# A change to a kernel

A Trainium2 kernel in Tile. Each change is traced through the code before it is run; then its result is given, and at the end why.

## The inputs

The reference program's inputs, by name, type and shape:

~~~text
x: float32 [4, 32, 128, 128]
L0_conv_norm1_w: float32 [1]
L0_conv_norm1_b: float32 [1]
L0_conv_Kcw: float32 [1, 32, 32, 17, 2]
L0_conv_Ksw: float32 [32, 1]
L0_conv_Qcw: float32 [1, 32, 32, 17, 2]
L0_conv_Qsw: float32 [32, 1]
L0_conv_Vcw: float32 [1, 32, 32, 17, 2]
L0_conv_Vsw: float32 [32, 1]
L0_conv_Pcw: float32 [32, 1, 64, 33, 2]
L0_conv_Psw: float32 [1, 32]
L0_conv_attn_w: float32 [1]
L0_conv_attn_b: float32 [1]
L0_conv_norm2_w: float32 [1]
L0_conv_norm2_b: float32 [1]
L0_conv_m0cw: float32 [1, 1, 64, 33, 2]
L0_conv_m0sw: float32 [1, 1]
L0_conv_m1cw: float32 [1, 1, 64, 33, 2]
L0_conv_m1sw: float32 [1, 1]
L0_conv_mon_w: float32 [1]
L0_conv_mon_b: float32 [1]
L1_attn_W1: float32 [256, 16]
L1_attn_b1: float32 [16]
L1_attn_w2: float32 [16, 1]
L1_attn_b2: float32 [1]
L1_ffn_router_w: float32 [128, 8]
L1_ffn_router_b: float32 [8]
L1_ffn_expert_w: float32 [8, 128, 128]
L1_ffn_expert_b: float32 [8, 128]
~~~

## The kernel

This version passes the check below. Parts that the changes do not touch are left out, as marked.

~~~python
import numpy as np
import concourse.bass as bass
import concourse.tile as tile
from concourse import mybir
from concourse.masks import make_identity
F32 = mybir.dt.float32
AF = mybir.ActivationFunctionType
ALU = mybir.AluOpType
AX = mybir.AxisListType
PSUM = bass.MemoryType.PSUM
P = 128
B, T, H, C = 4, 32, 128, 128
NH = 32
KX, KY = 64, 33
KA = 17
GI = 8
NPIX = H * C
# ... lines 18 to 20 left out
NE = 8
IC = 1024
NB = IC // P
# ... lines 24 to 28 left out
def _constants():
    w = np.arange(P)
    kx = np.concatenate([np.arange(32), np.arange(-32, 0)])
    ky = np.arange(KY)
    th = 2 * np.pi / P
    c, s = np.cos(th * np.outer(w, kx)), np.sin(th * np.outer(w, kx))
    rows = np.concatenate([c, -s, -c], 1)
# ... lines 36 to 47 stand in the diff
    comb = np.zeros((4, 32, 3, 32))
    comb[0, :, 0], comb[3, :, 0] = eye, -eye
    comb[1, :, 1], comb[2, :, 1] = eye, eye
    comb[:, :, 2] = -comb[:, :, 0]
    halves = np.concatenate([np.eye(64), np.eye(64)], 0)
# ... lines 53 to 64 stand in the diff
    groups = []
    a = 0
    for m in GROUP_SIZES:
        s = np.zeros((A + 1, 2**m), np.float32)
        for n in range(2**m):
            for i in range(m):
                s[a + i, n] = -1.0 if n >> i & 1 else 1.0
        groups.append(s)
        a += m
    groups[0][A] = 1.0
    return np.concatenate(groups, 1)
def _inv_std(nc, small, out, var, eps, nhalf):
    n = out.shape[1]
    ve = small.tile([P, n], F32, name="ve", tag=f"ve{n}")
# ... lines 79 to 85 stand in the diff
    pools.append(tc.tile_pool(name="l0_x", bufs=2))
    const, ps, images = (p.__enter__() for p in pools)
    def load(b):
        xt = images.tile([P, T, C], F32, name=f"x_{b}", tag="x")
        for g in range(0, T, GI):
            eng = nc.sync if g % 16 == 0 else nc.scalar
            eng.dma_start(out=xt[:, g : g + GI], in_=x[b, g : g + GI].rearrange("t w c -> w t c"))
        return xt
# ... lines 94 to 101 stand in the diff
        return cst[:, at[0] - n : at[0]]
# ... lines 103 to 109 stand in the diff
    ident = const.tile([P, P], F32, name="ident")
    make_identity(nc, ident)
    mean_w = const.tile([P, P], F32, name="mean_w")
    nc.vector.memset(mean_w, 0.5 / P)
    one_of_8 = const.tile([P, 39], F32, name="one_of_8")
    nc.vector.memset(one_of_8, 0.0)
# ... lines 116 to 154 stand in the diff
    gb = const.tile([P, 2, 2, NM], F32, name="gb")
    hs = const.tile([NH, 4], F32, name="hs")
    nc.scalar.dma_start(out=hs, in_=heads)
    ks, qs, vs, psw = (hs[:, i : i + 1] for i in range(4))
    pv = const.tile([2 * NH, 1], F32, name="pv")
    nc.scalar.dma_start(out=pv[:NH], in_=heads[:, 2:3])
    nc.scalar.dma_start(out=pv[NH:], in_=heads[:, 2:3])
    psw2 = const.tile([2 * NH, 1], F32, name="psw2")
    nc.scalar.dma_start(out=psw2[:NH], in_=heads[:, 3:4])
    nc.scalar.dma_start(out=psw2[NH:], in_=heads[:, 3:4])
    nc.vector.tensor_mul(pv, pv, psw2)
    work = [
        tc.tile_pool(name="l0_grp", bufs=2),
        tc.tile_pool(name="l0_small", bufs=1),
        tc.tile_pool(name="l0_modes", bufs=1),
    ]
    grp, small, modes = (p.__enter__() for p in work)
    pools += work
    flip = [0]
    def evacuate(out, in_):
        flip[0] = (flip[0] + 1) % 3
        if flip[0]:
            nc.scalar.copy(out, in_)
        else:
            nc.vector.tensor_copy(out, in_)
    def per_image(name):
        return small.tile([P, T], F32, name=name, tag=name)
    def scalars(op, name, a, b):
        out = per_image(name)
        if isinstance(b, float) or b.shape[1] == 1:
# ... lines 185 to 198 left out
    def stats(name, st):
        pk = small.tile([P, 2, T], F32, name="pk", tag="pk")
        sq = small.tile([P, T, 2], F32, name="pk_sq", tag="pk_sq")
        nc.vector.tensor_tensor(pk[:, 0], st[:, :, 1], st[:, :, 4], ALU.add)
        nc.vector.tensor_tensor(pk[:, 1], st[:, :, 2], st[:, :, 5], ALU.add)
        nc.vector.tensor_mul(sq, st[:, :, 1::3], st[:, :, 1::3])
        nc.vector.scalar_tensor_tensor(
            pk[:, 1], pk[:, 1], 1.0 / 64, sq[:, :, 0], ALU.mult, ALU.add
        )
        nc.vector.tensor_tensor(pk[:, 1], pk[:, 1], sq[:, :, 1], ALU.add)
        m = ps.tile([P, 2, T], F32, name="m", tag="wide")
        nc.tensor.matmul(m, mean_w, pk, start=True, stop=True)
        mean, var = per_image(f"{name}_mean"), per_image(f"{name}_var")
        nc.vector.tensor_copy(mean, m[:, 0])
        nc.vector.tensor_mul(var, mean, mean)
        nc.vector.tensor_tensor(var, m[:, 1], var, ALU.subtract)
        return mean, var
    def forward(images, c1, c2, take, change=None):
        n = c1.shape[1]
        z = grp.tile([P, GI, 192], F32, name="z", tag="z")
        for k in range(0, GI, 2):
            pz = ps.tile([P, 2, 192], F32, name="pz", tag="a")
            for j in range(2):
                nc.tensor.matmul(pz[:, j], images[k + j], rows, start=True, stop=True)
            evacuate(z[:, k : k + 2], pz)
        if change is not None:
            change(z)
        for k in range(0, GI, 4):
            px = ps.tile([P, 4, n], F32, name="px", tag="b")
            for j in range(4):
# ... lines 229 to 234 stand in the diff
            for j in range(4):
                nc.tensor.matmul(pv2[:, j], spec[:, k + j], inv, start=True, stop=True)
            v = grp.tile([2 * KY, 4, P], F32, name="v", tag="v", bufs=3)
            evacuate(v, pv2)
            four = ps.tile([P, 4, C], F32, name="four", tag="b")
            for j in range(4):
                nc.tensor.matmul(four[:, j], v[:, j], icol, start=True, stop=True)
            take(k, four)
# ... lines 243 to 245 left out
    GROUPS = range(0, T, GI)
    def sums(name, matrix, src):
        m = ps.tile(list(src.shape), F32, name=name, tag="wide")
        nc.tensor.matmul(m, matrix, src, start=True, stop=True)
        return m
    def one(name, n=1):
        return small.tile([P, n], F32, name=name, tag=name)
    def image_sums(b, xt):
        rows8 = ps.tile([64, 4, C], F32, name="rows8", tag="wide")
        for g in GROUPS:
            xx2 = grp.tile([P, GI, C], F32, name="xx2", tag="pr", bufs=6)
            nc.scalar.activation(xx2, xt[:, g : g + GI], AF.Square)
            for h in range(2):
                m = g // 4 + h
                for k, src in enumerate((xt[:, 4 * m : 4 * m + 4], xx2[:, 4 * h : 4 * h + 4])):
                    nc.tensor.matmul(
                        rows8[32 * k : 32 * k + 32],
                        one_of_8[:, 7 - m : 39 - m],
                        src,
# ... lines 265 to 267 left out
        ev = grp.tile([64, 4, C], F32, name="ev", tag="v", bufs=3)
        nc.scalar.copy(ev, rows8)
        s12 = ps.tile([P, 2, 512], F32, name="s12", tag="wide")[:, :, :T]
        for j in range(4):
            for k in range(2):
                r = slice(32 * k, 32 * k + 8)
                nc.tensor.matmul(s12[:, k, j::4], ev[r, j], ident[r, r], start=True, stop=True)
        sv = small.tile([P, 2, T], F32, name="sv", tag="pk_sq")
        nc.vector.tensor_copy(sv, s12)
        tot = one("tot", 2)
        nc.vector.tensor_reduce(tot, sv, AX.X, ALU.add)
        mg = sums("mg", group, tot)
# ... lines 280 to 283 left out
        nc.vector.tensor_tensor(gv, mg[:, 1:2], gv, ALU.subtract)
        gr, _ = inv_std("gn_r", gv, 1)
        gs = one("gs")
        nc.vector.tensor_mul(gs, gm, gr)
        both = small.tile([P, 2, 32], F32, name="both", tag="both")
        nc.vector.tensor_scalar(both[:, 0], of_group, gr, None, ALU.mult)
        nc.vector.tensor_scalar(both[:, 1], of_group, gs, -1.0, ALU.mult, ALU.mult)
        by_group = small.tile([P, 2, 32], F32, name="by_group", tag="by_group")
# ... lines 292 to 299 stand in the diff
        nc.vector.tensor_scalar(gs128, gs, 128.0, None, ALU.mult)
        gg = one("gg")
        nc.vector.tensor_mul(gg, gs, gs128)
        gr2 = one("gr2")
        nc.vector.tensor_mul(gr2, gr, gr)
        grs = one("grs")
        nc.vector.tensor_scalar(grs, gs, gr, -2.0, ALU.mult, ALU.mult)
        y12 = small.tile([P, 2, T], F32, name="y12", tag="pk")
        nc.vector.tensor_scalar(y12[:, 0], sv[:, 0], gr, gs128, ALU.mult, ALU.subtract)
# ... lines 309 to 312 left out
        nc.vector.tensor_scalar(y12, y12, 1.0 / NPIX, None, ALU.mult)
        my = sums("my", ones, y12)
        ym, yv = per_image("ym"), per_image("yv")
        nc.vector.tensor_copy(ym, my[:, 0])
        nc.vector.tensor_mul(yv, ym, ym)
        nc.vector.tensor_tensor(yv, my[:, 1], yv, ALU.subtract)
        yr, _ = inv_std("n1_r", yv)
        ysc = scalars(ALU.mult, "n1_s", yr, par[:, N1W : N1W + 1])
        return by_group, colg, m128, ysc
    normed = image_sums(0, loaded)
    prep_pool = tc.tile_pool(name="l0_prep", bufs=1)
    prep = prep_pool.__enter__()
    def padded(src, name, tag):
        raw = prep.tile([NH, 32, KA, 2], F32, name=f"{name}_raw", tag="raw", bufs=2)
        nc.sync.dma_start(out=raw, in_=src)
        out = []
        for ri in range(2):
            t = prep.tile([NH, KX, KA], F32, name=f"{name}_{ri}", tag=f"{tag}_{ri}")
            nc.gpsimd.memset(t, 0.0)
            nc.vector.tensor_copy(t[:, 0:16, :], raw[:, 0:16, :, ri])
            nc.vector.tensor_copy(t[:, 48:64, :], raw[:, 16:32, :, ri])
            c0 = prep.tile([NH, KX], F32, name=f"{name}_c0_{ri}", tag=f"c0_{ri}")
            nc.vector.tensor_copy(c0, t[:, :, 0])
            op = ALU.add if ri == 0 else ALU.subtract
            nc.vector.tensor_tensor(t[:, 1:, 0], c0[:, 1:], c0[:, :0:-1], op)
            nc.vector.tensor_scalar(t[:, 1:, 0], t[:, 1:, 0], 0.5, None, ALU.mult)
            if ri == 1:
                nc.vector.memset(t[:, 0:1, 0], 0.0)
            out.append(t)
        return out
    k_re, k_im = padded(kcw, "k", "k")
    q_re, q_im = padded(qcw, "q", "q")
    nc.vector.tensor_scalar(k_re, k_re, ks, None, ALU.add)
    nc.vector.tensor_scalar(q_re, q_re, qs, None, ALU.add)
    t1 = prep.tile([NH, KX, KA], F32, name="t1")
    t2 = prep.tile([NH, KX, KA], F32, name="t2")
    wd = prep.tile([NH, KA, 2, KX], F32, name="wd", tag="wd")
    for part, (a, b, c, d, op) in enumerate(
        (
            (q_re, k_re, q_im, k_im, ALU.add),
            (q_im, k_re, q_re, k_im, ALU.subtract),
        )
    ):
# ... lines 356 to 358 left out
        for half in range(2):
            view = wd[:, :, half, :].rearrange("n y x -> n x y")
            nc.vector.tensor_scalar(view, t1, 128.0, None, ALU.mult)
        nc.vector.tensor_scalar(wd[:, 0], wd[:, 0], 0.5, None, ALU.mult)
        dst = (w_re, w_im)[part]
        for y0 in range(0, KA, 16):
            n = min(16, KA - y0)
            pt = ps.tile([P, 16, NH], F32, name="pt", tag="a")
# ... lines 367 to 373 left out
    nc.vector.memset(w_re[96:97, 0], 0.0)
# ... lines 375 to 380 left out
    pq = ps.tile([NH, NH], F32, name="pq", tag="a")
    nc.tensor.matmul(pq, ones_n, qkd, start=True, stop=True)
    nc.vector.tensor_copy(qk, pq)
    def spectra_of_images(b, xt, normed):
        _, colg, m128, ysc = normed
        n = 1 + 2 * KY
        xx = modes.tile([P, T, n], F32, name=f"xx_{b}", tag="xx")
        for g in GROUPS:
            def scaled(k, px):
                i = slice(g + k, g + k + 4)
                nc.vector.tensor_tensor(
                    xx[:, i], px, ysc[:, i].unsqueeze(2).to_broadcast([P, 4, n]), ALU.mult
                )
            def less_mean(z):
                nc.vector.tensor_scalar(z[:, :, 0], z[:, :, 0], m128, None, ALU.subtract)
                nc.vector.tensor_scalar(z[:, :, P], z[:, :, P], m128, None, ALU.add)
            forward([xt[:, g + t] for t in range(GI)], colg[:, 0], colg[:, 1], scaled, less_mean)
        nc.vector.tensor_copy(xx[0:1, :, 1 + KY], par[0:1, N1B : N1B + 1].to_broadcast([1, T]))
        nc.vector.tensor_copy(xx[64:65, :, 1], par[64:65, N1B : N1B + 1].to_broadcast([1, T]))
        nc.vector.tensor_copy(xx[32:33, :, 0], xx[32:33, :, 1 + KY + 32])
        nc.vector.memset(xx[96:97, :, 0], 0.0)
        xd = dram.tile([T, 2, KX, KY], F32, name=f"xd_{b}")
        for part in range(2):
            nc.sync.dma_start(
                out=xd[:, part].rearrange("t x y -> x t y"),
                in_=xx[64 * part : 64 * part + 64, :, 1 + KY :],
            )
        xm = modes.tile([P, 2 * KA, T], F32, name=f"xm_{b}", tag="xm")
        for k, y0 in enumerate((1 + KY, 1)):
# ... lines 410 to 413 left out
    def value_weights():
        v_re, v_im = padded(vcw, "v", "k")
        pw = prep.tile([NH, KX, KY, 2], F32, name="pw")
        nc.sync.dma_start(out=pw, in_=pcw)
        p1 = prep.tile([NH, KX, KA], F32, name="p1", tag="q_0")
        nc.vector.tensor_scalar(p1, pw[:, :, :KA, 0], psw, None, ALU.add)
        gd = dram.tile([2, NH, NM], F32, name="gd")
        for ri, (b, d, op) in enumerate(
            ((v_re, v_im, ALU.subtract), (v_im, v_re, ALU.add))
        ):
            g = prep.tile([NH, KX, KY], F32, name=f"g{ri}", tag="wd")
            nc.scalar.activation(g, pw[:, :, :, ri], AF.Copy, scale=vs)
# ... lines 426 to 429 left out
            nc.sync.dma_start(out=gd[ri], in_=g.rearrange("n x y -> n (x y)"))
            for k in range(2):
                nc.sync.dma_start(
                    out=gb[:, k, ri],
                    in_=gd[ri, 16 * k : 16 * k + 16].unsqueeze(0).to_broadcast([8, 16, NM]),
                )
    def attention_weights(b, front):
        xx, xm, _ = front
        xs = per_image("xs")
        nc.vector.tensor_copy(xs, xx[:, :, 0])
        xp = ps.tile([P, KA, T], F32, name="xp", tag="wide")
# ... lines 441 to 443 left out
        so = ps.tile([T, T], F32, name="so", tag="wide")
        xh = per_image("xh")
        nc.vector.tensor_scalar(xh, xs, 0.5, None, ALU.mult)
        for yy in range(KA, 32):
            nc.tensor.matmul(so, xx[:, :, 1 + KY + yy], xx[:, :, 1 + KY + yy], start=yy == KA, stop=False)
        nc.tensor.matmul(so, xh, xs, start=False, stop=True)
        sod = grp.tile([T, T, T], F32, name="sod", tag="pr", bufs=6)
        nc.vector.tensor_tensor(
            sod,
            ident[:T, :T].unsqueeze(2).to_broadcast([T, T, T]),
            so.unsqueeze(1).to_broadcast([T, T, T]),
            ALU.mult,
        )
        sp = ps.tile([P, T, 16], F32, name="sp", tag="b")
        for yy in range(KA):
            xs_p = xp[:, yy].unsqueeze(2).to_broadcast(tt)
            xs_s = xm[:, yy].unsqueeze(2).to_broadcast(tt)
            pa = grp.tile(tt, F32, name="pa", tag="pr", bufs=6)
            pb = grp.tile(tt, F32, name="pb", tag="pr", bufs=6)
            for k, t in enumerate((pa, pb)):
                other = xm[:, k * KA + yy].unsqueeze(1).to_broadcast(tt)
# ... lines 465 to 468 left out
            for j, (wt, pp, h) in enumerate(
                (w, p, h) for w, p in ((w_re, pa), (w_im, pb)) for h in range(2)
# ... lines 471 to 478 left out
        spt = grp.tile([P, T, 16], F32, name="spt", tag="v", bufs=3)
        nc.scalar.copy(spt, sp)
        nn = [2 * NH, T, 16]
        sc = ps.tile(nn, F32, name="sc", tag="wide")
        for h in range(2):
# ... lines 484 to 490 left out
            nc.tensor.matmul(
                sc[32 * h : 32 * h + 32],
                halves[:, 32 * h : 32 * h + 32],
# ... lines 494 to 497 left out
        ph = grp.tile(nn, F32, name="ph", tag="pr", bufs=6)
        mx = small.tile([2 * NH, 16], F32, name="mx", tag="mx")
        nc.vector.tensor_reduce(mx, sc.rearrange("n s t -> n t s"), AX.X, ALU.max)
        nc.vector.tensor_tensor(ph, sc, mx.unsqueeze(1).to_broadcast(nn), ALU.subtract)
        nc.scalar.activation(ph, ph, AF.Exp)
        sm = small.tile([2 * NH, 16], F32, name="sm", tag="mx")
        nc.vector.tensor_reduce(sm, ph.rearrange("n s t -> n t s"), AX.X, ALU.add)
        nc.vector.reciprocal(sm, sm)
        nc.vector.tensor_tensor(ph, ph, sm.unsqueeze(1).to_broadcast(nn), ALU.mult)
        prd = dram.tile([2, T, 16, T], F32, name=f"prd_{b}")
        pr = big.tile([P, 4, 2, T], F32, name=f"pr_{b}", tag="prob")
# ... lines 509 to 514 left out
                    in_=ph[p0 : p0 + 16],
                )
            eng = nc.scalar if k else nc.sync
            eng.dma_start(
                out=pr[:, :, k], in_=prd[k].rearrange("(i s) n t -> (s n) i t", i=4)
            )
        return ph, pr
# ... lines 522 to 528 stand in the diff
    for b in range(B):
        xt = loaded
        by_group, _, _, ysc = normed
        xd = front[2]
        if b + 1 < B:
            loaded = load(b + 1)
        ph, pr = weights
        cp = per_image("cp")
        sel = scalars(ALU.mult, "sel", same, ysc)
        for h in range(2):
            r = slice(32 * h, 32 * h + 32)
            cm = ps.tile([P, T, 16], F32, name="cm", tag="a")
            nc.tensor.matmul(cm, pv[r].to_broadcast([NH, P]), ph[r], start=True, stop=True)
            cd = grp.tile([P, T, 16], F32, name="cd", tag="v", bufs=3)
            nc.vector.tensor_tensor(cd, cm, sel.unsqueeze(2).to_broadcast([P, T, 16]), ALU.mult)
            nc.vector.tensor_reduce(
                cp[:, 16 * h : 16 * h + 16], cd.rearrange("p s t -> p t s"), AX.X, ALU.add
            )
        nc.vector.tensor_add(cp, cp, same)
        bd = small.tile([P, 4, T], F32, name="bd", tag="bd")
        nc.vector.tensor_tensor(
            bd,
            block.unsqueeze(2).to_broadcast([P, 4, T]),
            cp.unsqueeze(1).to_broadcast([P, 4, T]),
            ALU.mult,
        )
        q = big.tile([P, T, C], F32, name=f"q_{b}", tag="q")
        def skips(c0):
            px = ps.tile([P, 4, P], F32, name="pxt", tag="a")
            for k in range(4):
                for j in range(4):
                    nc.tensor.matmul(
                        px[32 * j : 32 * j + 32, k],
# ... lines 562 to 566 left out
            xq = grp.tile([P, 4, P], F32, name="xq", tag="v", bufs=3)
            for k in range(4):
                g = c0 // 4 + k
                nc.scalar.activation(
                    xq[:, k],
                    px[:, k],
                    AF.Identity,
                    bias=by_group[:, 1, g : g + 1],
                    scale=by_group[:, 0, g : g + 1],
                )
            sk = ps.tile([P, 16, T], F32, name="sk", tag="b")
            for k in range(4):
                nc.tensor.matmul(
# ... lines 580 to 586 stand in the diff
            m = nk * KY
            po = ps.tile([P, NK * KY], F32, name="po", tag="a")[:, :m]
            for i in range(4):
                xb = late.tile([P, 2, NK * KY], F32, name="xb", tag="xb")[:, :, :m]
                for r in range(2):
                    nc.sync.dma_start(
                        out=xb[:, r],
                        in_=xd[8 * i : 8 * i + 8, r, x0 : x0 + nk]
                        .rearrange("s x y -> s (x y)")
                        .unsqueeze(1)
                        .to_broadcast([8, 16, m]),
                    )
                xw = ps.tile([P, 2, 512], F32, name="xw", tag="wide")[:, :, :m]
                for r in range(2):
                    nc.scalar.copy(xw[:, r], xb[:, r])
                for k in range(2):
                    for ri in range(2):
                        u = grp.tile([P, 2, NK * KY], F32, name="u", tag="pr", bufs=6)[:, :, :m]
                        gk = gb[:, k, ri, x0 * KY : x0 * KY + m].unsqueeze(1).to_broadcast([P, 2, m])
                        if (2 * k + ri + 4 * i) % 8 in (1, 4, 6):
# ... lines 607 to 609 left out
                        for r in range(2):
                            j = 2 * ri + r
                            nc.tensor.matmul(
                                po[32 * j : 32 * j + 32],
                                pr[:, i, k],
                                u[:, r],
                                start=i == 0 and k == 0,
                                stop=i == 3 and k == 1,
                            )
                if i % 2 and at_c < C:
# ... lines 620 to 626 stand in the diff
            for k in range(n):
                for part in range(2):
                    nc.tensor.matmul(
                        py[64 * part : 64 * part + 64, k],
                        rs[:, :, y0 + k],
                        comb[:, 32 * part : 32 * part + 64],
# ... lines 633 to 635 left out
            evacuate(yf[:, :, :, y0 : y0 + n].rearrange("p t r y -> p y r t"), py[:, :n])
        st = grp.tile([P, T, 6], F32, name="st", tag="st")
        for g in GROUPS:
            def add_p(k, four):
                i = slice(g + k, g + k + 4)
                nc.vector.tensor_tensor(q[:, i], q[:, i], four, ALU.add)
                for t in range(g + k, g + k + 4):
                    nc.vector.bn_stats(st[:, t], q[:, t])
            inverse(yf[:, g : g + GI].rearrange("p t r y -> p t (r y)"), add_p)
# ... lines 645 to 650 left out
        nc.vector.tensor_mul(r2, r2, ra)
        nc.vector.tensor_scalar(r2, r2, par[:, N2W : N2W + 1], None, ALU.mult)
        xr = xt
        def add_attention(g):
            for t in range(g, g + GI):
                nc.vector.scalar_tensor_tensor(
# ... lines 657 to 699 stand in the diff
        hq = scalars(ALU.mult, "hq", ve, r0)
        nc.vector.tensor_scalar(hq, hq, par[:, S0 : S0 + 1], None, ALU.mult)
        hs0 = scalars(ALU.mult, "hs0", r0, r2)
        hb = scalars(ALU.mult, "hb", r2, qm)
        nc.vector.tensor_scalar(hb, hb, -1.0, par[:, N2B : N2B + 1], ALU.mult, ALU.add)
        nc.vector.tensor_scalar(hb, hb, par[:, S0 : S0 + 1], None, ALU.mult)
        gl = big.tile([P, T, C], F32, name=f"g_{b}", tag="y")
        st = grp.tile([P, T, 6], F32, name="st", tag="st")
        for g in GROUPS:
            def gelu(k, four):
                for j in range(4):
                    t = g + k + j
                    nc.vector.scalar_tensor_tensor(
                        gl[:, t], q[:, t], hq[:, t : t + 1], four[:, j], ALU.mult, ALU.add
                    )
                    nc.scalar.activation(
                        gl[:, t],
                        gl[:, t],
                        AF.Gelu,
                        bias=hb[:, t : t + 1],
# ... lines 720 to 726 stand in the diff
            normed = image_sums(b + 1, loaded)
        glm, glv = stats("gl", st)
# ... lines 729 to 736 stand in the diff
        nc.vector.tensor_scalar(vc, vc, s1, 2.0, ALU.mult, ALU.mult)
        nc.vector.tensor_mul(v1, v1, r1)
        nc.vector.tensor_mul(v1, v1, r1)
        nc.vector.tensor_tensor(v1, v1, vc, ALU.add)
        nc.vector.tensor_scalar(vc, glv, s1, s1, ALU.mult, ALU.mult)
        nc.vector.tensor_tensor(v1, v1, vc, ALU.add)
        rm, _ = inv_std("rm", v1)
# ... lines 744 to 751 left out
        if b + 1 < B:
            weights = attention_weights(b + 1, front)
        for g in GROUPS:
            i = slice(g, g + GI)
            for t in range(g, g + GI):
# ... lines 757 to 761 left out
                    scale=c2[:, t : t + 1],
                )
            nc.gpsimd.tensor_tensor(xr[:, i], xr[:, i], gl[:, i], ALU.add)
            def last(k, four):
                for j in range(4):
                    t = g + k + j
# ... lines 768 to 774 stand in the diff
def layer1(tc, x1, w1t_in, signs, vec17, expert_w, expert_b, router_w, small_row, out):
    nc = tc.nc
    nblk = T
    pools = [
        tc.tile_pool(name="l1_const", bufs=1),
        tc.tile_pool(name="l1_keys", bufs=2),
        tc.tile_pool(name="l1_work", bufs=2),
        tc.tile_pool(name="l1_small", bufs=2),
        tc.tile_pool(name="l1_ps", bufs=1, space=PSUM),
    ]
    const, keys, work, small, ps = (p.__enter__() for p in pools)
# ... lines 786 to 789 left out
    nc.sync.dma_start(out=par, in_=small_row.partition_broadcast(P))
# ... lines 791 to 794 left out
    we = const.tile([P, NE, C], F32, name="we")
# ... lines 796 to 811 left out
    nc.vector.tensor_scalar(centre[:, :P], ident, 1.0 / C, None, ALU.subtract)
    nc.vector.memset(centre[:, P:], 1.0 / C)
    def misc(name):
        return ps.tile([P, 512], F32, name=name, tag="m")
    mean = const.tile([P, P], F32, name="mean")
    nc.vector.memset(mean, 1.0 / C)
    eb = work.tile([P, NE, C], F32, name="eb", tag="xt", bufs=1)
# ... lines 819 to 822 left out
    for w, row in (
        (wr, par[:, RB : RB + NE]),
        (we[:, :4].rearrange("p e c -> p (e c)"), eb[:, :4].rearrange("p e c -> p (e c)")),
        (we[:, 4:].rearrange("p e c -> p (e c)"), eb[:, 4:].rearrange("p e c -> p (e c)")),
    ):
        n = w.shape[1]
        pm = misc("pm")[:, :n]
        nc.tensor.matmul(pm, mean, w, start=True, stop=True)
        nc.vector.tensor_tensor(w, w, pm, ALU.subtract)
        nc.vector.scalar_tensor_tensor(w, row, 1.0 / C, w, ALU.mult, ALU.add)
# ... lines 833 to 847 left out
    one = const.tile([P, 1], F32, name="one1")
    nc.vector.memset(one, 1.0)
    pc = misc("pc")
    for k, m in enumerate((mk, mq)):
# ... lines 852 to 860 left out
    def norm_pieces(src, dst, nb, beside=True):
        st = small.tile([P, NB, 6], F32, name="st", tag="ln_st", bufs=3)
        mv = small.tile([P, NB, 2], F32, name="mv", tag="ln_mv", bufs=3)
        r = small.tile([P, NB], F32, name="r", tag="ln_r", bufs=3)
        mr = small.tile([P, NB], F32, name="mr", tag="ln_mr", bufs=3)
        engine = nc.gpsimd if beside else nc.vector
        def stats(k0):
            for k in range(k0, k0 + 2):
                nc.vector.bn_stats(st[:, k], src[:, k])
# ... lines 870 to 872 left out
        def scale():
            v = slice(0, nb)
            engine.tensor_scalar(r[:, v], mv[:, v, 1], 1e-5, None, ALU.add)
            nc.gpsimd.tensor_tensor(r[:, v], r[:, v], nhalf.to_broadcast([P, nb]), ALU.pow)
            engine.tensor_tensor(mr[:, v], mv[:, v, 0], r[:, v], ALU.mult)
            engine.tensor_scalar(mr[:, v], mr[:, v], 1.0, None, ALU.subtract)
        def apply(k0):
            for k in range(k0, k0 + 2):
                engine.tensor_scalar(
                    dst[:, k], src[:, k], r[:, k : k + 1], mr[:, k : k + 1], ALU.mult, ALU.subtract
                )
        sums = [(NONE, 0.6, 0.0, lambda k=k: stats(k)) for k in range(0, nb, 2)]
        after = [(NONE, 0.6, 0.0, lambda k=k: aggregate(k)) for k in range(0, nb, 4)]
# ... lines 886 to 889 left out
    def transpose_half(src, xt, h):
        pt = misc("pt")
        for j in range(4):
            nc.tensor.transpose(pt[:, j * P : (j + 1) * P], src[:, 4 * h + j, :], ident)
        nc.vector.tensor_copy(xt[:, h * 512 : (h + 1) * 512], pt)
    def prepare(b, i0, own, beside):
        kx, ke, kf = own
        xc = work.tile([P, NB, C], F32, name="xc", tag="xc", bufs=4)
        nc.sync.dma_start(out=xc, in_=x1[b, i0 : i0 + NB].rearrange("t w c -> w t c"))
        own_kx = kx[:, i0 : i0 + NB]
        xt = work.tile([P, IC], F32, name="xt", tag="xt", bufs=1)
        qe, qf = (work.tile([P, IC], F32, name=n, tag=n, bufs=3) for n in ("qe", "qf"))
        def exchange(dst, src):
            nc.sync.dma_start(out=dst[:64], in_=src[64:])
            nc.sync.dma_start(out=dst[64:], in_=src[:64])
        def as_keys(h):
            i = slice(i0 * P + h * 512, i0 * P + (h + 1) * 512)
            pz = misc("pz")
            nc.tensor.matmul(pz, mk, xt[:, h * 512 : (h + 1) * 512], start=True, stop=True)
            nc.scalar.activation(ke[:, i], pz, AF.Exp, bias=kbias)
            ks = work.tile([P, 512], F32, name="ks", tag="ks", bufs=1)
            nc.gpsimd.tensor_scalar(ks, ke[:, i], kmul, None, ALU.mult)
            exchange(kf[:, i], ks)
        def as_queries(h):
            i = slice(h * 512, (h + 1) * 512)
            pz = misc("pz")
# ... lines 916 to 919 left out
        sums, after = norm_pieces(xc, own_kx, NB, beside)
# ... lines 921 to 925 left out
    def finish(b, i0, nb, att):
# ... lines 927 to 929 left out
        def stat(tag):
            return small.tile([P, NB], F32, name=tag, tag=tag)[:, :nb]
# ... lines 932 to 949 left out
        hot1, hot2, wgt = (
            small.tile([P, NB, NE], F32, name=n, tag=n)[:, :nb] for n in ("hot1", "hot2", "wgt")
        )
        top1, top2, vm, w1 = (stat(n) for n in ("top1", "top2", "vm", "w1"))
        at = {}
# ... lines 955 to 979 left out
        def weights():
# ... lines 981 to 984 left out
        def experts(k, e0):
            px = misc("px").rearrange("p (e c) -> p e c", c=C)
# ... lines 987 to 998 left out
        sums, after = norm_pieces(xc, x2, nb)
# ... lines 1000 to 1023 left out
    sums = {}
# ... lines 1025 to 1036 left out
    def operands(u, part):
        c, h, _, _, parts = units[u]
        k, q = state[c][0][1 + part], state[c][1][part]
        for g, r0, n in ((0, 0, 64), (1, 64, 32), (2, 96, 32)):
            r0 = (r0 + 64 * part) % P
            for n_part, (jb, q0, c0, c1) in enumerate(parts):
                j = slice(jb * P, (jb + 1) * P)
                i = h * QC + q0
                yield g, n_part, c0, c1, k[r0 : r0 + n, j], q[r0 : r0 + n, i : i + c1 - c0]
    def products(u):
        todo = []
        if u < len(units):
            d = ps.tile([P, 3, 512], F32, name="d", tag="d")
            live[u, "d"] = d
            todo += [(d[:, g, c0:c1], g, p, k, q) for g, p, c0, c1, k, q in operands(u, 0)]
        if 0 <= u - 1 < len(units):
            n = ps.tile([P, 1, 512], F32, name="n0", tag="n0"), ps.tile(
# ... lines 1054 to 1062 left out
    def attend(u):
        c, h, _, is_last, parts = units[u]
        kx = state[c][0][0]
        if parts[0][0] == 0:
            sums[c, h] = ps.tile([P, 512], F32, name="po", tag="o")
# ... lines 1068 to 1078 left out
        if is_last:
            att = work.tile([P, QC], F32, name="att", tag="att", bufs=6)
            nc.vector.tensor_copy(att, po)
            sums[c, h] = att
    first_unit = [min(u for u, v in enumerate(units) if v[0] == c) for c in range(len(chunks))]
# ... lines 1084 to 1093 left out
    with tc.manual_schedule():
        for u in range(len(units) + 4):
            products(u)
            if u < len(units):
                lo = units[u][2]
                r = work.tile([P, 3, QC], F32, name="r", tag="r", bufs=3)
# ... lines 1100 to 1102 left out
            if 0 <= u - 1 < len(units):
# ... lines 1104 to 1106 left out
                for g, part in ((slice(0, 1), n[0]), (slice(1, 3), n[1])):
                    nc.vector.tensor_tensor(r[:, g, lo:], part[:, :, lo:], r[:, g, lo:], ALU.mult)
                e = work.tile([P, QC], F32, name="e", tag="e", bufs=5)
# ... lines 1110 to 1123 left out
            if 0 <= u - 4 < len(units):
                attend(u - 4)
                c, h, _, is_last, _ = units[u - 4]
                if is_last and c == len(chunks) - 1:
                    b, i0 = chunks[c]
                    ending.append((b, i0 + h * QB, QB, [sums[c, h]]))
                elif is_last and h == 1:
                    ending.append((*chunks[c], NB, [sums[c, h] for h in range(2)]))
# ... lines 1132 to 1134 left out
            if ending and (not ended or len(ended) == 1 and len(ended[0]) <= 2 * NB):
                ended.append(finish(*ending.pop(0)))
# ... lines 1137 to 1140 left out
            for pieces in queues:
                while pieces:
# ... lines 1143 to 1148 left out
                    if kind in (SOME, KEEPS) and keeper and keeper[0] is not pieces:
# ... lines 1150 to 1156 left out
        while ended or ending:
            if ending and (not ended or len(ended) == 1 and len(ended[0]) <= 2 * NB):
                ended.append(finish(*ending.pop(0)))
# ... lines 1160 to 1166 left out
def kernel(**inputs):
    import concourse.bacc as bacc
    from concourse.bass_utils import run_bass_kernel_spmd
    l0 = {k[8:]: np.asarray(v) for k, v in inputs.items() if k.startswith("L0_conv_")}
    l1 = {k[3:]: np.asarray(v) for k, v in inputs.items() if k.startswith("L1_")}
    by_p, inv_cols = _constants()
    row = [l0[k] for k in ("norm1_w", "norm1_b", "attn_w", "attn_b", "norm2_w", "norm2_b")]
# ... lines 1174 to 1188 stand in the diff
        "inv_cols": inv_cols,
        "w1t": np.transpose(l1["attn_W1"].reshape(2, P, A), (2, 0, 1)),
        "signs": _signs(),
        "vec17": np.stack(
            [
                np.concatenate([l1["attn_b1"].reshape(-1), np.zeros(1, np.float32)]),
                np.concatenate([l1["attn_w2"].reshape(-1), l1["attn_b2"].reshape(-1)]),
# ... lines 1196 to 1202 left out
    arrays = {f"in_{k}": np.ascontiguousarray(v) for k, v in arrays.items()}
    nc = bacc.Bacc("TRN2", target_bir_lowering=False, num_devices=1)
    t = {
        k[3:]: nc.dram_tensor(k, v.shape, mybir.dt.from_np(v.dtype), kind="ExternalInput").ap()
        for k, v in arrays.items()
    }
    out = nc.dram_tensor("out", (B, T, H, C), F32, kind="ExternalOutput").ap()
    with tile.TileContext(nc) as tc, tc.tile_pool(
        name="dram", bufs=1, space=bass.MemoryType.DRAM
    ) as dram:
# ... lines 1213 to 1219 stand in the diff
        )
        layer1(
            tc,
            x1,
            *(t[k] for k in ("w1t", "signs", "vec17", "expert_w", "expert_b", "router_w", "small_row")),
            out,
# ... lines 1226 to 1228 left out
~~~

## The check

Each version is built for the chip and then run in the instruction-level simulator with its race detector on. The run must end, and the outputs must be finite and agree with the reference within bounds. A version can fail by a data race, a semaphore race, a deadlock, NaN or inf, wrong values, a read of memory that it has not written, or a refusal by the build. The simulator fills memory that was never written with NaN and refuses most reads of bytes that still belong to an earlier tile. Tile gives a tile its slot at its first write; tiles of one tag take their slots in the order in which the code first writes them, while other ready work may be reordered; a deadlock over slots is found when the kernel is built. The race detector takes semaphore waits and drains, with what follows from them, as order. Queue order serves between TensorE's matmuls and transposes, except in the row-tile case below; on another engine it does not order a compute instruction's write after an earlier compute instruction's read, whatever the distance. It also counts as data races, when nothing orders them, two engines on one PSUM bank and 32-partition quadrant, reads included; two matmuls from different row tiles of one tiling mode into one bank and quadrant; and two Pool instructions in which different Q7 cores both read or both write the same 16 partitions, the cores being counted from each operand's start partition. A wait on an engine's compute instruction covers its earlier compute instructions. Most reads of SBUF or PSUM bytes last written under another tensor's name are refused, padding included.

## Change 1, to the kernel above

~~~diff
--- before.py
+++ after.py
@@ -36,12 +36,19 @@
     inv_rows = np.concatenate([c.T, -s.T], 0)
     angle = th * np.outer(w, ky)
     cc, cs = np.cos(angle), np.sin(angle)
-    cols1 = np.concatenate([cc[:, 32:33], cs, cc, -cs], 1) / NPIX
-    cols2 = np.concatenate([0 * cc[:, :1], -cc, cs, cc], 1) / NPIX
+    cols1 = np.concatenate([cc[:, 32:33], cs, cc], 1) / NPIX
+    cols2 = np.concatenate([0 * cc[:, :1], -cc, cs], 1) / NPIX
     twice = np.where(ky == 0, 1.0, 2.0)[:, None]
     re, im = twice * cc.T, -twice * cs.T
-    inv_cols = np.concatenate([re, im], 0)
+    inv_cols = np.zeros((KR, 2, P))
+    inv_cols[: 2 * KY, 0] = np.concatenate([re, im], 0)
+    inv_cols[:KY, 1], inv_cols[64:, 1] = re, -im
+    z = np.zeros((P, 31))
+    mcol = [np.concatenate(v, 1) / NPIX for v in ((cc, z, cs), (cs, z, -cc), (-cs, z, cc))]
     p = np.arange(P)
+    twice_p = np.where(p[:, None] % 64 == 0, 1.0, 2.0)
+    half = [(p[:, None] < 64).astype(np.float64), (p[:, None] >= 64).astype(np.float64)]
+    rows_of = np.concatenate([twice_p * half[0], twice_p * half[1], *half], 1)
     same = (p[:, None] % 32 == np.arange(32)[None, :]).astype(np.float64)
     block = (p[:, None] // 32 == np.arange(4)[None, :]).astype(np.float64)
     eye = np.eye(32)
@@ -53,12 +60,13 @@
     group = (p[:, None] // 4 == p[None, :] // 4) / (4.0 * NPIX / C * T)
     of_group = p[:, None] // 4 == np.arange(32)[None, :]
     by_p = np.concatenate(
-        [rows, inv_rows, cols1, cols2, same, block, comb.reshape(P, 96), halves, group, of_group / 4],
+        [rows, inv_rows, cols1, cols2, *mcol, same, block, twice_p, rows_of, comb.reshape(P, 96), halves, group, of_group / 4],
         1,
     )
     return by_p.astype(np.float32), inv_cols.astype(np.float32)
-NX = 1 + 3 * KY
-NCONST = 192 + 128 + 2 * NX + 32 + 4 + 96 + 64 + P + 32
+NX = 1 + 2 * KY
+KR = 64 + KY
+NCONST = 192 + 128 + 2 * NX + 3 * KR + 32 + 4 + 1 + 4 + 96 + 64 + P + 32
 NM = KX * KY
 NK = 13
 def _signs():
@@ -79,7 +87,7 @@
     nc.vector.tensor_scalar(ve, var, eps, None, ALU.add)
     nc.gpsimd.tensor_tensor(out, ve, nhalf.to_broadcast([P, n]), ALU.pow)
 def layer0(
-    tc, x, kcw, qcw, vcw, pcw, m0cw, m1cw, mcol0, heads, small_row, by_p, inv_cols, dram, x1
+    tc, x, kcw, qcw, vcw, pcw, modes_w, modes_m, heads, small_row, by_p, inv_cols, dram, x1
 ):
     nc = tc.nc
     pools = [tc.tile_pool(name="l0_const", bufs=1), tc.tile_pool(name="l0_ps", bufs=2, space=PSUM)]
@@ -94,8 +102,9 @@
     loaded = load(0)
     cst = const.tile([P, NCONST], F32, name="cst")
     nc.sync.dma_start(out=cst, in_=by_p)
-    icol = const.tile([2 * KY, P], F32, name="icol")
-    nc.sync.dma_start(out=icol, in_=inv_cols)
+    icols = const.tile([KR, 2, P], F32, name="icols")
+    nc.sync.dma_start(out=icols, in_=inv_cols)
+    icol, icol_m = icols[: 2 * KY, 0], icols[:, 1]
     at = [0]
     def columns(n):
         at[0] += n
@@ -103,7 +112,8 @@
     rows = columns(192)
     inv = columns(128)
     cols1, cols2 = columns(NX), columns(NX)
-    same, block = columns(32), columns(4)
+    mcol, mcol_re, mcol_im = columns(KR), columns(KR), columns(KR)
+    same, block, twice, rows_of = columns(32), columns(4), columns(1), columns(4)
     comb, halves, group, of_group = columns(96), columns(64), columns(P), columns(32)
     par = const.tile([P, NSMALL], F32, name="par")
     nc.sync.dma_start(out=par, in_=small_row.partition_broadcast(P))
@@ -116,39 +126,28 @@
     nc.vector.memset(one_of_8[:, 7:8], 1.0)
     ones = const.tile([P, P], F32, name="ones")
     nc.vector.memset(ones, 1.0)
-    mcw, energy, cross = [], [], []
-    for n, src in enumerate((m0cw, m1cw)):
-        t = const.tile([P, KY, 2], F32, name=f"mcw{n}_raw", tag="mcw_raw")
-        m = const.tile([P, 2], F32, name=f"mcol{n}")
-        for half in range(2):
-            rows_h = slice(half * KX, (half + 1) * KX)
-            nc.scalar.dma_start(out=t[rows_h], in_=src)
-            nc.scalar.dma_start(out=m[rows_h], in_=mcol0[n])
-        w = const.tile([P, 2, KY], F32, name=f"mcw{n}")
-        nc.vector.tensor_copy(w, t.rearrange("p y r -> p r y"))
-        mcw.append(w)
-        sq = const.tile([P, 2, KY], F32, name=f"msq{n}")
-        nc.vector.tensor_mul(sq, w, w)
-        en = const.tile([P, KY], F32, name=f"energy{n}")
-        nc.vector.tensor_tensor(en, sq[:, 0], sq[:, 1], ALU.add)
-        lone = const.tile([P, 1], F32, name=f"lone{n}")
-        nc.vector.tensor_scalar(lone, en[:, 0:1], 0.5, None, ALU.mult)
-        nc.vector.tensor_scalar(en, en, 2.0, None, ALU.mult)
-        h = const.tile([P, 2], F32, name=f"hermitian{n}")
-        nc.vector.tensor_tensor(h[:, 0:1], w[:, 0, 0:1], m[:, 0:1], ALU.add)
-        nc.vector.tensor_tensor(h[:, 1:2], w[:, 1, 0:1], m[:, 1:2], ALU.subtract)
-        nc.vector.tensor_scalar(h, h, 0.5, None, ALU.mult)
-        cr = const.tile([P, KY], F32, name=f"cross{n}")
-        nc.vector.tensor_scalar(cr, w[:, 0], 2.0, None, ALU.mult)
-        nc.vector.tensor_copy(cr[:, 0:1], h[:, 0:1])
-        nc.vector.tensor_mul(h, h, h)
-        nc.vector.tensor_tensor(en[:, 0:1], h[:, 0:1], h[:, 1:2], ALU.add)
+    mre, mim, cross = [], [], []
+    for n in range(2):
+        w = const.tile([KR, 2, KX], F32, name=f"mw{n}")
+        nc.vector.memset(w, 0.0)
+        m = const.tile([KR, 2, KX], F32, name=f"mm{n}", tag="mm")
         for r in (0, 64):
-            nc.vector.tensor_copy(en[r + 32 : r + 33, 0:1], lone[r + 32 : r + 33])
-            for v in (en, cr):
-                nc.vector.memset(v[r : r + 1, 0:1], 0.0)
-        energy.append(en)
-        cross.append(cr)
+            nc.scalar.dma_start(out=w[r : r + KY], in_=modes_w[n])
+            nc.scalar.dma_start(out=m[r : r + 1], in_=modes_m[n])
+        for r in (0, 64):
+            for k in (slice(1, 32), slice(33, 64)):
+                h = w[r : r + 1, :, k]
+                nc.vector.tensor_tensor(h[:, 0], h[:, 0], m[r : r + 1, 0, k], ALU.add)
+                nc.vector.tensor_tensor(h[:, 1], h[:, 1], m[r : r + 1, 1, k], ALU.subtract)
+                nc.vector.tensor_scalar(h, h, 0.5, None, ALU.mult)
+            nc.vector.memset(w[r : r + 1, :, 0:1], 0.0)
+        wi = const.tile([KR, 2, KX], F32, name=f"mi{n}")
+        nc.vector.tensor_scalar(wi[:, 0], w[:, 1], -1.0, None, ALU.mult)
+        nc.vector.tensor_copy(wi[:, 1], w[:, 1])
+        mre.append(w[:, 0])
+        mim.append(wi)
+    cross = const.tile([KR, KX], F32, name="cross")
+    nc.vector.tensor_scalar(cross, mre[1], twice[:KR], None, ALU.mult)
     w_re = const.tile([P, KA, NH], F32, name="w_re")
     w_im = const.tile([P, KA, NH], F32, name="w_im")
     qk = const.tile([NH, NH], F32, name="qk")
@@ -229,6 +228,29 @@
                 nc.tensor.matmul(px[:, j], z[:, k + j, :P], c1, start=True, stop=False)
                 nc.tensor.matmul(px[:, j], z[:, k + j, 64:], c2, start=False, stop=True)
             take(k, px)
+    def forward_rows(images, take):
+        z = grp.tile([P, GI, 2, KX], F32, name="zr", tag="z")
+        for k in range(0, GI, 4):
+            pz = ps.tile([P, 4, P], F32, name="pz4", tag="a")
+            for j in range(4):
+                nc.tensor.matmul(pz[:, j], images[k + j], rows[:, :P], start=True, stop=True)
+            evacuate(z[:, k : k + 4].rearrange("p t r x -> p t (r x)"), pz)
+            px = ps.tile([KR, 4, 2, KX], F32, name="px4", tag="b")
+            four = slice(k, k + 4)
+            nc.tensor.matmul(px, mcol, z[:, four], start=True, stop=False)
+            nc.tensor.matmul(px[:, :, 0], mcol_re, z[:, four, 1], start=False, stop=False)
+            nc.tensor.matmul(px[:, :, 1], mcol_im, z[:, four, 0], start=False, stop=True)
+            take(k, px)
+    def inverse_rows(spec, take):
+        for k in range(0, GI, 4):
+            pv2 = ps.tile([P, 4, P], F32, name="pv4", tag="a")
+            for j in range(4):
+                nc.tensor.matmul(pv2[:, j], spec[:, k + j], icol_m, start=True, stop=True)
+            v = grp.tile([P, 4, P], F32, name="vr", tag="v", bufs=3)
+            evacuate(v, pv2)
+            four = ps.tile([P, 4, C], F32, name="four4", tag="b")
+            nc.tensor.matmul(four, inv, v, start=True, stop=True)
+            take(k, four)
     def inverse(spec, take):
         for k in range(0, GI, 4):
             pv2 = ps.tile([2 * KY, 4, P], F32, name="pv2", tag="a")
@@ -292,8 +314,8 @@
         nc.vector.tensor_copy(by_group, sums("bg", ones, both))
         n = 1 + 2 * KY
         colg = small.tile([P, 2, n], F32, name="colg", tag="colg")
-        nc.vector.tensor_scalar(colg[:, 0], cols1[:, :n], gr, None, ALU.mult)
-        nc.vector.tensor_scalar(colg[:, 1], cols2[:, :n], gr, None, ALU.mult)
+        nc.vector.tensor_scalar(colg[:, 0], cols1, gr, None, ALU.mult)
+        nc.vector.tensor_scalar(colg[:, 1], cols2, gr, None, ALU.mult)
         m128 = one("m128")
         nc.vector.tensor_scalar(m128, gm, 128.0, None, ALU.mult)
         gs128 = one("gs128")
@@ -522,7 +544,7 @@
     front = spectra_of_images(0, loaded, normed)
     value_weights()
     prep_pool.__exit__(None, None, None)
-    work = [tc.tile_pool(name="l0_big", bufs=1), tc.tile_pool(name="l0_xb", bufs=4)]
+    work = [tc.tile_pool(name="l0_big", bufs=1), tc.tile_pool(name="l0_xb", bufs=3)]
     big, late = (p.__enter__() for p in work)
     pools += work
     weights = attention_weights(0, front)
@@ -580,7 +602,8 @@
                     sk[:, 4 * k : 4 * k + 4], xq[:, k], bd, start=True, stop=True
                 )
             nc.scalar.copy(q[:, :, c0 : c0 + 16], sk.rearrange("w c t -> w t c"))
-        rs = big.tile([P, KX, KY], F32, name=f"rs_{b}", tag="rs")
+        both = big.tile([P, 2, NM], F32, name=f"rs_{b}", tag="spec")
+        rs = both[:, 0].rearrange("p (x y) -> p x y", y=KY)
         at_c = 0
         for x0 in range(0, KX, NK):
             nk = min(NK, KX - x0)
@@ -620,7 +643,7 @@
                     skips(at_c)
                     at_c += 16
             nc.scalar.copy(rs[:, x0 : x0 + nk].rearrange("p x y -> p (x y)"), po)
-        yf = big.tile([P, T, 2, KY], F32, name=f"yf_{b}", tag="spec")
+        yf = both[:, 1].rearrange("p (t r y) -> p t r y", t=T, r=2)
         for y0 in range(0, KY, 8):
             n = min(8, KY - y0)
             py = ps.tile([P, 8, 2, T], F32, name="py", tag="b")
@@ -657,43 +680,57 @@
                     xr[:, t], q[:, t], ra[:, t : t + 1], xr[:, t], ALU.mult, ALU.add
                 )
         def spectra(layer, src):
-            w = mcw[layer]
-            spec = big.tile([P, T, 2 * KY], F32, name="spec", tag="spec")
-            sq = big.tile([P, 2, T, KY], F32, name="sqx", tag=("y", "rs")[layer])
-            shape = [P, 4, 2, KY]
-            def over_modes(ri):
-                return w[:, ri].unsqueeze(1).unsqueeze(1).to_broadcast(shape)
-            def halves(t):
-                return t.rearrange("p t (r y) -> p t r y", r=2)
+            spec = big.tile([KR, T, 2, KX], F32, name="spec", tag="spec")
+            sq = big.tile([KR, 2, T // 2, 2, KX], F32, name="sqs", tag="yq"[layer])
+            shape = [KR, 4, 2, KX]
+            w_re = mre[layer].unsqueeze(1).unsqueeze(1).to_broadcast(shape)
+            w_im = mim[layer].unsqueeze(1).to_broadcast(shape)
+            def square(n, t, src):
+                r = slice(64, KR) if t >= 16 else slice(0, 64)
+                k = t % 16
+                nc.scalar.activation(sq[r, n, k : k + 4], src[r], AF.Square)
             for g in GROUPS:
                 def weighted(k, px):
                     i = slice(g + k, g + k + 4)
-                    part = grp.tile([P, 4, 2 * KY], F32, name="part", tag="part", bufs=3)
-                    nc.scalar.activation(sq[:, 0, i], px[:, :, KY : 2 * KY], AF.Square)
+                    part = grp.tile(shape, F32, name="part", tag="part", bufs=2)
+                    if layer:
+                        square(1, g + k, px)
+                    nc.vector.tensor_tensor(spec[:, i], px, w_re, ALU.mult)
+                    nc.vector.tensor_tensor(part, px[:, :, ::-1], w_im, ALU.mult)
+                    nc.gpsimd.tensor_tensor(spec[:, i], spec[:, i], part, ALU.add)
+                    square(0, g + k, spec[:, i])
+                forward_rows([src[:, g + t] for t in range(GI)], weighted)
+            return spec, sq
+        def weighed(name, sq, weights=None):
+            s = small.tile([KR, T // 2], F32, name=f"{name}_s", tag=f"{name}_s")
+            for k in range(0, T // 2, 8):
+                part = sq[:, k : k + 8]
+                if weights is not None:
                     nc.vector.tensor_tensor(
-                        halves(spec[:, i]), halves(px[:, :, KY:]), over_modes(0), ALU.mult
+                        part,
+                        part,
+                        weights.unsqueeze(1).unsqueeze(1).to_broadcast([KR, 8, 2, KX]),
+                        ALU.mult,
                     )
-                    nc.vector.tensor_tensor(
-                        halves(part), halves(px[:, :, : 2 * KY]), over_modes(1), ALU.mult
-                    )
-                    nc.gpsimd.tensor_tensor(spec[:, i], spec[:, i], part, ALU.add)
-                forward([src[:, g + t] for t in range(GI)], cols1[:, 1:], cols2[:, 1:], weighted)
-            nc.vector.memset(spec[0:1, :, 0], 0.0)
-            return spec, sq
-        def weighed(name, sq, weights):
-            t = sq[:, 1]
-            nc.vector.tensor_tensor(
-                t, sq[:, 0], weights.unsqueeze(1).to_broadcast([P, T, KY]), ALU.mult
-            )
-            s = per_image(f"{name}_s")
-            nc.vector.tensor_reduce(s, t, AX.X, ALU.add)
+                else:
+                    for r in (0, 64):
+                        lone = part[r : r + 1, :, :, 32]
+                        nc.gpsimd.tensor_scalar(lone, lone, 0.5, None, ALU.mult)
+                nc.vector.tensor_reduce(
+                    s[:, k : k + 8], part.rearrange("p t r x -> p t (r x)"), AX.X, ALU.add
+                )
             m = ps.tile([P, T], F32, name="ms", tag="wide")
-            nc.tensor.matmul(m, ones, s, start=True, stop=True)
+            for h in range(2):
+                k = h + (0 if weights is None else 2)
+                by_row = rows_of[:KR, k : k + 1].to_broadcast([KR, P])
+                nc.tensor.matmul(
+                    m[:, 16 * h : 16 * h + 16], by_row, s, start=True, stop=True
+                )
             out = per_image(name)
             nc.vector.tensor_copy(out, m)
             return out
         spec, sq = spectra(0, q)
-        v0 = weighed("v0", sq, energy[0])
+        v0 = weighed("v0", sq[:, 0])
         nc.vector.tensor_mul(v0, v0, r2)
         nc.vector.tensor_mul(v0, v0, r2)
         r0, ve = inv_std("r0", v0)
@@ -720,7 +757,7 @@
                         scale=hs0[:, t : t + 1],
                     )
                     nc.vector.bn_stats(st[:, t], gl[:, t])
-            inverse(spec[:, g : g + GI], gelu)
+            inverse_rows(spec[:, g : g + GI].rearrange("p t r x -> p t (r x)"), gelu)
             add_attention(g)
         logarithms()
         if b + 1 < B:
@@ -729,8 +766,8 @@
         spec, sq = spectra(1, gl)
         if b + 1 < B:
             front = spectra_of_images(b + 1, loaded, normed)
-        v1 = weighed("v1", sq, energy[1])
-        vc = weighed("vc", sq, cross[1])
+        v1 = weighed("v1", sq[:, 0])
+        vc = weighed("vc", sq[:, 1], cross)
         r1, _ = inv_std("r1", v1)
         s1 = par[:, S1 : S1 + 1]
         nc.vector.tensor_mul(vc, vc, r1)
@@ -768,7 +805,7 @@
                     nc.vector.scalar_tensor_tensor(
                         xr[:, t], four[:, j], c3[:, t : t + 1], xr[:, t], ALU.mult, ALU.add
                     )
-            inverse(spec[:, i], last)
+            inverse_rows(spec[:, i].rearrange("p t r x -> p t (r x)"), last)
             nc.sync.dma_start(out=x1[b, i].rearrange("t w c -> w t c"), in_=xr[:, i])
     for p in reversed(pools):
         p.__exit__(None, None, None)
@@ -1174,15 +1211,15 @@
     row += [l0["mon_w"], l0["mon_b"], l0["m0sw"], l0["m1sw"], l1["attn_b2"]]
     row += [l1["attn_b1"], l1["attn_w2"], l1["ffn_router_b"]]
     heads = [l0["Ksw"], l0["Qsw"], l0["Vsw"], l0["Psw"].reshape(NH, 1)]
+    mode_weights = [l0[k][0, 0] for k in ("m0cw", "m1cw")]
     arrays = {
         "x": np.asarray(inputs["x"]),
         "kcw": l0["Kcw"][0],
         "qcw": l0["Qcw"][0],
         "vcw": l0["Vcw"][0],
         "pcw": l0["Pcw"][:, 0],
-        "m0cw": l0["m0cw"][0, 0],
-        "m1cw": l0["m1cw"][0, 0],
-        "mcol0": np.stack([l0[k][0, 0, -np.arange(KX) % KX, 0] for k in ("m0cw", "m1cw")]),
+        "modes_w": np.stack([np.transpose(w, (1, 2, 0)) for w in mode_weights]),
+        "modes_m": np.stack([w[-np.arange(KX) % KX, 0].T[None] for w in mode_weights]),
         "heads": np.concatenate(heads, 1),
         "small_row": np.concatenate([r.reshape(-1) for r in row]),
         "by_p": by_p,
@@ -1213,7 +1250,7 @@
         x1 = dram.tile([B, T, H, C], F32, name="x1")
         layer0(
             tc,
-            *(t[k] for k in ("x", "kcw", "qcw", "vcw", "pcw", "m0cw", "m1cw", "mcol0")),
+            *(t[k] for k in ("x", "kcw", "qcw", "vcw", "pcw", "modes_w", "modes_m")),
             *(t[k] for k in ("heads", "small_row", "by_p", "inv_cols")),
             dram,
             x1,
~~~

### Trace

1. The hunks, in order.
 - `_constants`: drops the third block of `cols1`/`cols2`; `inv_cols` becomes (97, 2, 128); adds three `mcol` tables, `twice_p` and `rows_of`; changes `by_p`, `NX`, `KR`, `NCONST`.
 - `layer0` head: `icols`, `icol`, `icol_m`, and new column slices.
 - Weights: `energy`/`cross` replaced by `mre`, `mim`, `cross`; tag `mm`.
 - New `forward_rows` and `inverse_rows` on tags `z`, `a`, `b`, `v`.
 - `colg` uses whole `cols1`/`cols2`. Pool `l0_xb` goes from 4 bufs to 3.
 - `rs` and `yf` become halves of one tile of tag `spec`.
 - `spectra`/`weighed` rewritten: `spec` with ky on partitions, `sq` on tags `y` and `q`.
 - Callers, and the host arrays `modes_w`, `modes_m`.

2. Do the constant columns line up? `cols1` is 1+33+33 = 67 = `NX`. Each `mcol` table is 33+31+33 = 97 = `KR`. The `by_p` order (rows, inverse, cols1, cols2, three mcol, same, block, twice, four `rows_of`) equals the order of the `columns` calls. `NCONST` adds 3*97, 1 and 4. `inv_cols[64:, 1]` has 33 rows, and `-im` has 33. They line up.

3. Is the forward transform right? `rows[:, :P]` is `[c, -s]`, so `z` holds A (r=0) and B' (r=1), each [128, 64] per image. The spectrum is (A + iB')(cc - i cs), so Re = A cc + B' cs and Im = B' cc - A cs.
 - r=0: `mcol` on A plus `mcol_re` on B' gives Re on rows 0-32 and A cs - B' cc = -Im on rows 64-96.
 - r=1: `mcol` on B' plus `mcol_im` on A gives Im on rows 0-32 and Re on rows 64-96.
 - Rows 33-63 come from zero columns, so they are written zeros rather than unwritten memory.

4. PSUM in `forward_rows`: `px4` is 4*2*64 = 512 fp32, one bank. The first matmul has `start=True` over all 512 columns; the next two add to 256 columns each with `start=False`. The Trainium skill's PSUM page says a matmul without the first flag adds where the bit is set, and the first one set every column in all four quadrants. The last `stop=True` names only r=1; that page measures the last flag as having no effect. All three use the full row span, so row tiles do not differ. The sums stand.

5. Weighting: `px * w_re + px[:, :, ::-1] * w_im`, with `wi` holding (-w_im, w_im). Rows 0-32 give Re wr - Im wi and Im wr + Re wi. Rows 64-96 give -(Im wr + Re wi) and Re wr - Im wi. That is (Re', Im') above and (-Im', Re') below. The reversed step stays in the free dims, so the partition rule is untouched.

6. Inverse: `icol_m` is `re` on rows 0-32 and `-im` on 64-96, with im = -twice sin. r=0 yields twice(Re' cos - Im' sin), r=1 yields twice(Im' cos + Re' sin). Output partitions are (r, x), which match `inv` = [c.T; -s.T]. `matmul(four, inv, v)` has K=128 and 512 columns: one bank. Real part recovered.

7. The ky=0 column. `modes_w[n]` is [33, 2, 64], `modes_m[n]` is [1, 2, 64]; both match their DMA targets. Rows 0 and 64 get 0.5(w + conj m) for kx 1-31 and 33-63; kx=0 is zeroed; kx=32 stays raw. The old code left these raw and let the real part do the symmetrizing, with energy from the same h and a zero at kx=0. For kx=32 the old `lone` is half the raw energy; the new code halves `part[r, :, :, 32]`. For `cross` there, old h is 0.5(w+w) = w_re, and new is `mre * 1`. Values agree. `m` is written and read on rows 0 and 64 only, and `w` is fully memset first.

8. Is any `sq` element read without being written? With T=32: t=0 writes rows 0-63 at k=0-3; t=12 writes k=12-15; t=16 writes rows 64-96 at k=0-3; t=28 writes k=12-15. All 97 rows by 16 slots are filled. Plane 1 is written only when `layer` is 1 and read only by `vc`. Each half of the rows already holds Re²+Im², so one half per image suffices.

9. `weighed` reads `s` [97, 16] with `rows_of` columns 0/1 (twice_p by half) or 2/3 (plain halves, since `cross` carries `twice`). h=0 gives t 0-15 from rows 0-63, h=1 gives t 16-31. The two `start=True` groups cover disjoint columns and each completes alone. The zero-step `by_row` broadcast is an ordinary free-dim pattern.

10. Pool: `lone` runs on one partition, 0 or 64. Counted from the start, core 0 serves both, while core 4 serves partition 64 in the full-width Pool add that reads `gl`. Can these overlap in slot `y`? The Pool read of the old `gl` precedes the slot's release; the ACT squares wait for that release, and `lone` waits for the squares. Later, `gl` is written after the DVE reduction, which waits for `lone`. The chain orders them.

11. Slots. `y`: sq0, gl, next sq0. sq0's last read is in `weighed("v0")`, before `gl` is written. `q`: q, sq1, next q. The printed reads of `q` end in `gelu` and `add_attention`, before `spectra(1, gl)`. Lines 744-751 and 757-761 are left out, and nothing printed shows a late read of `q`. `spec`: both, spec0, spec1. `both` ends with `add_p`, before spectra(0); spec0 ends with the `gelu` inverses, before spectra(1). `mm` n=1 waits for the n=0 vector reads, whose DMAs are earlier on the queue. No cycle.

12. `both` is 2*2112 fp32; T*2*KY = 2112, so `yf` fits its half and `rs` the other. Neither half is read before its own evacuations, and both carry one tensor name.

13. Space, per partition. Big pool: rs 8448 + spec 8448 become 16896, and the 16384-byte sq fits `y` and `q`; net 0. `xb` loses 3432. `part` goes 3168 to 4096, +928. Const: cst +920, icols +512, weights 2816 in place of about 1888, near +2360. The net is about -144. In the prep phase, prep's roughly 61 KB plus the growth of about 3.3 KB stays near the old 64.4 KB big-plus-xb peak.

14. Engines: ACT reading `px[64:97]` starts at 64, and both PSUM readers sit on one tile, which Tile orders. The DVE pairs `h` and `m` start in the same quadrant.

15. Forecast: no fault follows from the printed lines. The riskiest new access is `sq` of layer 1 in slot `q`; `add_attention(g)` before `spectra(1, gl)` closes it as far as printed. A pass is expected.

Verdict before the run: it passes the check (chance of passing: 83 in 100).

### Result

The version passed the check.

## Why change 1 passed

A near version failed with a data race:

~~~text
PsumBankConflict: PSUM bank conflict (core 0): PE WRITE(ms_1863) and the earlier PE WRITE(ms_1863) both use PSUM bank 0, partitions 0-31, and nothing orders them: the earlier instruction is PE instruction #769 and engine PE is only synchronized with PE instructions through #763. PSUM collision: two Tensor Engine matmuls from different row tiles (stationary operands at SBUF partitions 0 and 64, tiling mode 64x128) write the same PSUM bank quadrant (partitions 0-127 and 0-127) without ordering. The PE array runs different row tiles of one tiling mode concurrently; on trn2 this is NRT error 1004 (PSUM_COLLISION) at 4 or more fp32 columns per matmul and silently wrong sums at 1-2 columns.
[cut]
~~~

From that version to this one:

~~~diff
--- before.py
+++ after.py
@@ -48,4 +48,6 @@
     p = np.arange(P)
     twice_p = np.where(p[:, None] % 64 == 0, 1.0, 2.0)
+    half = [(p[:, None] < 64).astype(np.float64), (p[:, None] >= 64).astype(np.float64)]
+    rows_of = np.concatenate([twice_p * half[0], twice_p * half[1], *half], 1)
     same = (p[:, None] % 32 == np.arange(32)[None, :]).astype(np.float64)
     block = (p[:, None] // 32 == np.arange(4)[None, :]).astype(np.float64)
@@ -59,5 +61,5 @@
     of_group = p[:, None] // 4 == np.arange(32)[None, :]
     by_p = np.concatenate(
-        [rows, inv_rows, cols1, cols2, *mcol, same, block, twice_p, comb.reshape(P, 96), halves, group, of_group / 4],
+        [rows, inv_rows, cols1, cols2, *mcol, same, block, twice_p, rows_of, comb.reshape(P, 96), halves, group, of_group / 4],
         1,
     )
@@ -65,5 +67,5 @@
 NX = 1 + 2 * KY
 KR = 64 + KY
-NCONST = 192 + 128 + 2 * NX + 3 * KR + 32 + 4 + 1 + 96 + 64 + P + 32
+NCONST = 192 + 128 + 2 * NX + 3 * KR + 32 + 4 + 1 + 4 + 96 + 64 + P + 32
 NM = KX * KY
 NK = 13
@@ -112,5 +114,5 @@
     cols1, cols2 = columns(NX), columns(NX)
     mcol, mcol_re, mcol_im = columns(KR), columns(KR), columns(KR)
-    same, block, twice = columns(32), columns(4), columns(1)
+    same, block, twice, rows_of = columns(32), columns(4), columns(1), columns(4)
     comb, halves, group, of_group = columns(96), columns(64), columns(P), columns(32)
     par = const.tile([P, NSMALL], F32, name="par")
@@ -719,9 +721,10 @@
                 )
             m = ps.tile([P, T], F32, name="ms", tag="wide")
-            by_row = (twice if weights is None else ones[:, 0:1]).to_broadcast([P, P])
             for h in range(2):
-                r = slice(64 * h, 64 * h + KY)
-                i = slice(16 * h, 16 * h + 16)
-                nc.tensor.matmul(m[:, i], by_row[r], s[r], start=True, stop=True)
+                k = h + (0 if weights is None else 2)
+                by_row = rows_of[:KR, k : k + 1].to_broadcast([KR, P])
+                nc.tensor.matmul(
+                    m[:, 16 * h : 16 * h + 16], by_row, s, start=True, stop=True
+                )
             out = per_image(name)
             nc.vector.tensor_copy(out, m)
~~~

The place most easily broken is the pair of matmuls in `weighed`. They fill columns 0-15 and 16-31 of one PSUM tile, `ms`, hence one bank and all four quadrants.

The near version cut both operands with `r = slice(64 * h, 64 * h + KY)`. That gave 33 contraction rows starting at partition 0 and then at 64, which are two row tiles. The message names exactly that: stationary operands at partitions 0 and 64, tiling mode 64x128, both writing `ms` in bank 0.

The passing version takes `by_row = rows_of[:KR, k : k + 1].to_broadcast([KR, P])` and the whole `s`. Both matmuls contract 97 rows from partition 0, so they share a row position and queue order serves. The zeros in `rows_of` choose the half that the slice used to choose. The unselected rows add finite values times zero. Rows 33-63 are selected for `h` = 0, with a weight that is not zero, and add nothing because they hold zeros, which come from the zero columns of `mcol`.

The deciding rule is in the message and in the Trainium skill's PSUM page: different row tiles of one mode must not write one bank and quadrant unordered. The page measured error 1004 at 4 or more columns per matmul; these write 16. The near version itself was not run on a chip. Before the change `weighed` used one matmul, `ones` by `s`, so no such pair existed there.

The trace in hindsight. The shape and index numbers recount as written. The terms that step 13 lists give its net of -144 bytes; it leaves out the three `_s` tiles of `weighed`, which shrink from 128 to 64 bytes each and only add room.

The deciding place is step 9. It has the right facts (`s` [97, 16], `rows_of` columns 0/1 or 2/3) but closes only on disjoint columns and separate groups. It never asks which row tiles the two matmuls occupy, though step 4 asks that of `forward_rows`. So the forecast holds without naming the guard, and step 15 ranks slot `q` as the riskiest access instead.

Step 11 rested partly on left-out lines for late reads of `q`. The pass settles that doubt, and the tight space in step 13, for the check only.

To carry over, when a reduction is split into several matmuls into one PSUM tile, check each stationary operand's start partition and row count: in one tiling mode, slices at 0 and 64 are different row tiles, and disjoint output columns in one bank and quadrant do not make them safe without a wait or an explicit drain.
